# Rebalanced last two edge chunks with an earlier fetch, and a batched final combine on the Vector engine

A Trainium2 kernel in raw Bass, reviewed for correctness before it was run.

## The reference

~~~python
import numpy as np
import jax
import jax.numpy as jnp
def _softmax(x, axis=-1):
    return jax.nn.softmax(x, axis=axis)
def _gelu(x):
    return jax.nn.gelu(x, approximate=True)
def _silu(x):
    return jax.nn.silu(x)
def _sigmoid(x):
    return jax.nn.sigmoid(x)
def _layernorm(x, axis=-1, eps=1e-05):
    m = jnp.mean(x, axis=axis, keepdims=True)
    v = jnp.var(x, axis=axis, keepdims=True)
    return (x - m) / jnp.sqrt(v + eps)
def _scatter_add(tgt, idx, src, axis=0):
    return tgt.at[idx].add(src)
def _segment_sum(src, seg, n):
    return jax.ops.segment_sum(src, seg, n)
kernel_name = 'mk_gnn_preln_d1_gnn_r8_b2c915'
def setup_inputs(seed: int=0):
    np.random.seed(seed)
    _w = jnp.asarray
    def _rec_inputs():
        import jax
        import jax.numpy as jnp
        _gk = jax.random.key(seed)
        x = -0.000202 + 1 * jax.random.normal(jax.random.fold_in(_gk, 1), (6250, 128), jnp.float32)
        src = jax.random.randint(jax.random.fold_in(_gk, 2), (100000,), 0, 6250, jnp.int32)
        dst = jax.random.randint(jax.random.fold_in(_gk, 3), (100000,), 0, 6250, jnp.int32)
        _o = jnp.argsort(dst, stable=True)
        src = src[_o]
        dst = dst[_o]
        edge_attr_128 = 9.41057e-06 + 1 * jax.random.normal(jax.random.fold_in(_gk, 11), (100000, 128), jnp.float32)
        return (x, src, dst, edge_attr_128)
    x, src, dst, edge_attr_128 = _rec_inputs()
    def _L0_gnn_setup():
        import jax, jax.numpy as jnp
        import numpy as np
        ALPHA = 0.2
        N_NODES = 6250
        N_EDGES = 200000
        IN_F = 128
        OUT_F = 128
        key = jax.random.key(seed)
        k1, k2, k3, k4, k5 = jax.random.split(key, 5)
        x = jax.random.normal(k1, (N_NODES, IN_F), dtype=jnp.float32)
        edge = jax.random.randint(k2, (2, N_EDGES), 0, N_NODES, dtype=jnp.int64)
        edge_embed = jax.random.normal(k3, (N_EDGES, OUT_F), dtype=jnp.float32)
        a = jax.random.normal(k4, (OUT_F, IN_F + OUT_F), dtype=jnp.float32) * (1.414 * np.sqrt(2.0 / (OUT_F + IN_F + OUT_F)))
        a_2 = jax.random.normal(k5, (1, OUT_F), dtype=jnp.float32) * (1.414 * np.sqrt(2.0 / (1 + OUT_F)))
        return {'x': x, 'edge': edge, 'edge_embed': edge_embed, 'a': a, 'a_2': a_2}
    _L0_gnn_all = _L0_gnn_setup()
    _L0_gnn_in = {k: v for k, v in _L0_gnn_all.items() if k in ('a', 'a_2')}
    del _L0_gnn_all
    return {'x': x, 'src': src, 'dst': dst, 'edge_attr_128': edge_attr_128, 'L0_gnn_a': _L0_gnn_in['a'], 'L0_gnn_a_2': _L0_gnn_in['a_2']}
def reference(x, src, dst, edge_attr_128, L0_gnn_a, L0_gnn_a_2):
    import jax
    import jax.numpy as jnp
    def _L0_gnn_ref(x, edge, edge_embed, a, a_2):
        import jax, jax.numpy as jnp
        import numpy as np
        ALPHA = 0.2
        N_NODES = 6250
        N_EDGES = 200000
        IN_F = 128
        OUT_F = 128
        n_nodes = x.shape[0]
        src = edge[0]
        edge_h = jnp.concatenate([x[src], edge_embed], axis=1)
        edge_m = jnp.einsum('ef,of->eo', edge_h, a)
        powers = -jax.nn.leaky_relu(edge_m @ a_2[0], negative_slope=ALPHA)
        edge_e = jnp.exp(powers)
        e_rowsum = jax.ops.segment_sum(edge_e, src, num_segments=n_nodes)
        e_rowsum = jnp.where(e_rowsum == 0.0, 1e-12, e_rowsum)
        h_prime = jax.ops.segment_sum(edge_e[:, None] * edge_m, src, num_segments=n_nodes)
        return h_prime / e_rowsum[:, None]
    edge_index = jnp.stack([src, dst])
    h = jnp.maximum(_layernorm(x, axis=-1), 0.0)
    x = x + _L0_gnn_ref(h, edge_index, edge_attr_128, L0_gnn_a, L0_gnn_a_2)
    return x
_drawn_inputs = setup_inputs
def setup_inputs(seed=0):
    import zlib
    import numpy as np
    out = dict(_drawn_inputs(seed))
    spreads = {}
    factors = {}
    for name, (base, spread) in spreads.items():
        noise = np.random.default_rng([zlib.crc32(name.encode()), seed]).standard_normal(out[name].shape)
        drawn = base * np.exp(spread * noise) if base else spread * noise
        out[name] = jnp.asarray(drawn.astype(out[name].dtype))
    for name, factor in factors.items():
        out[name] = (out[name] * factor).astype(out[name].dtype)
    return out
~~~

## The kernel before

This version passed the check below.

Parts that the change does not touch are left out, as marked.

~~~python
from contextlib import ExitStack
import numpy as np
import concourse.bass as bass
from concourse import mybir
ALU = mybir.AluOpType
ACT = mybir.ActivationFunctionType
F32 = mybir.dt.float32
BF16 = mybir.dt.bfloat16
I16 = mybir.dt.int16
I32 = mybir.dt.int32
U32 = mybir.dt.uint32
AX_X = mybir.AxisListType.X
ENGINE = mybir.EngineType
P = 128
NODES, EDGES, FEAT = 6250, 100000, 128
EPS = 1e-5
SLOPE = 0.2
TINY = 1e-12
WINDOWS = -(-NODES // P)
BUCKETS = WINDOWS + 1
LAST_ROWS = NODES - (WINDOWS - 1) * P
COLS = EDGES // P
TAIL = EDGES - COLS * P
GT = 8
RG = 7
RT = GT * RG
ROUNDS = -(-(COLS + 1) // RT)
TILES = ROUNDS * RT
GROUPS = ROUNDS * RG
LAST_FULL = COLS - (GROUPS - 1) * GT
CHUNKS = [2, 4, 4, 3, 1]
assert sum(CHUNKS) == ROUNDS and RT >= BUCKETS - 1
FIRST = [sum(CHUNKS[:c]) for c in range(len(CHUNKS))]
STEP_ROUND = [FIRST[c] + c for c in range(len(CHUNKS))]
STEP_ROUNDS = ROUNDS + len(CHUNKS)
STEPS = STEP_ROUNDS * RG
MAXT = max(CHUNKS) * RT
SLOTS = 2 * RG
ROW = FEAT + 4
PROB, SRC = FEAT, FEAT + 1
SPAN = 9
ACT_PAIRS = 4
BB = 10
ADD_LAG = 2
PER_BANK = 3
NO_CHECK = "the table's entries are clamped on chip"
FETCH = 5
AHEAD = 4
BLOCKS = -(-TILES // P)
PLAN = [
    ("stats",), ("count", 0), ("rank", 0), ("nodes",), ("feed", 0, 1), ("feed", 1, 1), ("feed", 2, 12),
    ("count", 1), ("rank", 1), ("feed", 14, 12), ("count", 2), ("feed", 26, 4), ("rank", 2),
    ("feed", 30, 5), ("count", 3), ("rank", 3), ("feed", 35, 7), ("count", 4), ("rank", 4), ("feed", 42, 5),
    ("pairs", 0, 0, 3, 47, 4), ("pairs", 1, 0, 5, 59, 4), ("pairs", 2, 0, 5, 79, 3),
    ("pairs", 3, 0, 1, 94, 4), ("pairs", 3, 1, 4, 98, 0), ("pairs", 4, 0, 2, 98, 0),
]
def stretches(c, r0, r1):
    cuts = {r0, r1} | {r for r in (CHUNKS[c] - 1, CHUNKS[c]) if r0 < r < r1}
    if c == 0 and r0 == 0:
        cuts.add(1)
    cuts = sorted(cuts)
    return list(zip(cuts, cuts[1:]))
def run_feeds(engine, g0, n, feed_group):
    if n == 1:
        feed_group(g0)
    else:
        with engine.Fori(g0, g0 + n) as g:
            feed_group(g)
def run_pairs(engine, c, r0, r1, g0, per, step, feed_group):
    after = {(j + 1) * RG // per - 1: j for j in range(per)}
    for lo, hi in stretches(c, r0, r1):
        def body(r):
            for k in range(RG):
                step(c, r, k)
                if k in after:
                    feed_group(g0 - per * r0 + per * r + after[k])
        if hi - lo == 1:
            body(lo)
        else:
            with engine.Fori(lo, hi) as r:
                body(r)
def early(c):
    return 0 < c < len(CHUNKS) - 2
def hot_buffer(k):
    return 2 if k == RG - 1 else k % 2
def gnn_kernel(nc, x, src, edge_attr, a, a_2, out):
    ctx = ExitStack()
    with ctx:
        def sb(name, shape, dt):
            return ctx.enter_context(nc.sbuf_tensor(name, shape, dt))
        def sem(name):
            return ctx.enter_context(nc.semaphore(name))
        ordered = nc.dram_tensor("ordered_rows", [TILES * P, ROW], F32, kind="Internal").ap()
        self_part = nc.dram_tensor("self_part", [P, WINDOWS * ROW], F32, kind="Internal").ap()
        places = nc.dram_tensor("places", [TILES, P], BF16, kind="Internal").ap()
        feed = sb("feed", [P, SLOTS * GT * ROW], F32)
        back = sb("back", [P, SLOTS * GT * ROW], F32)
        acc = sb("acc", [P, (BUCKETS + SPAN - 1) * ROW], F32)
        node_id = sb("node_id", [P, BUCKETS * ROW], I16)
        table = sb("table", [65, (STEPS + ADD_LAG) * GT * 2], I32)
        hots = sb("hots", [P, 3 * GT, P], F32)
        dist = sb("dist", [P, ACT_PAIRS, P], BF16)
        place_rows = sb("place_rows", [P, RG, GT * P], BF16)
        place_hot = sb("place_hot", [P, GT * P], BF16)
        window = sb("window", [P, GT], F32)
        chosen = sb("chosen", [P, GT, BUCKETS], F32)
        score_parts = sb("score_parts", [P, 3, BUCKETS], BF16)
        score_rest = sb("score_rest", [P, BUCKETS], F32)
        src_row = sb("src_row", [P, TILES], I32)
        src16 = sb("src16", [P, TILES], I16)
        bucket = sb("bucket", [P, TILES], BF16)
        dest = sb("dest", [P, SLOTS * GT], U32)
        junk = sb("junk", [P, GT, P], F32)
        edge_w = sb("edge_w", [P, FEAT], F32)
        A2T = sb("A2T", [P, FEAT], F32)
        A1w = sb("A1w", [P, FEAT + 1], F32)
        ident = sb("ident", [P, P], F32)
        ident_bf = sb("ident_bf", [P, P], BF16)
        below = sb("below", [P, P], BF16)
        above = sb("above", [P, P], BF16)
        ones_bf = sb("ones_bf", [P, P], BF16)
        zeros = sb("zeros", [1, PER_BANK * (FEAT + 1)], BF16)
        lane = sb("lane", [P, 1], F32)
        bucket_no = sb("bucket_no", [P, BUCKETS], F32)
        bucket_no_bf = sb("bucket_no_bf", [P, BUCKETS], BF16)
        ends = sb("ends", [P, BUCKETS + 1], BF16)
        shift = sb("shift", [P, BUCKETS], F32)
        first_pair = sb("first_pair", [BUCKETS, 2], F32)
        first_pair_i = sb("first_pair_i", [BUCKETS, 1], I32)
        edge_score = sb("edge_score", [P, GT], F32)
        node_part = sb("node_part", [P, GT], F32)
        zed = sb("zed", [P, GT], F32)
        leaky = sb("leaky", [P, 2, GT], F32)
# ... lines 134 to 136 left out
        denom = sb("denom", [P, WINDOWS], F32)
        inv = sb("inv", [P, WINDOWS], F32)
        kept = sb("kept", [P, WINDOWS], F32)
        pair_no = sb("pair_no", [P, MAXT + RT], I16)
        psum_set = sb("psum_set", [65, MAXT + RT + GT], I16)
        half = back[:, :].bitcast(BF16)
        hot = half[:, 0:BUCKETS * MAXT]
        count = half[:, BUCKETS * MAXT:2 * BUCKETS * MAXT]
        f0 = BUCKETS * MAXT
        picked = back[:, f0:f0 + BB * MAXT]
        assert f0 + (BB + 1) * MAXT <= SLOTS * GT * ROW and BUCKETS % BB == 0 and RT < MAXT
        rank_i, part_a, part_b, part_c = (picked[:, n * MAXT:(n + 1) * MAXT].bitcast(I32) for n in range(4))
        row_win, row_tile, row_wrap = (picked[0:65, n * MAXT:(n + 2) * MAXT] for n in (4, 6, 8))
        started = back[0:BUCKETS, f0 + BB * MAXT:f0 + (BB + 1) * MAXT].bitcast(BF16)
        a_sb = hots[:, 14:16, :].rearrange("p c f -> p (c f)")
        a2_row = hots[0:1, 16, :]
        ones_row = hots[0:1, 17, :]
        a2_wide = hots[:, 18, :]
        place_bf = hots[:, 0:RG, :].bitcast(BF16).rearrange("p c f -> p (c f)")[:, 0:TILES]
        placeT = hots[:, 20:24, :].bitcast(BF16).rearrange("p c f -> p (c f)")[:, 0:BLOCKS * P]
        stats = feed[:, (SLOTS * GT - 3) * ROW:(SLOTS * GT - 3) * ROW + 6 * WINDOWS]
        psum = ctx.enter_context(nc.psum_tensor("psum", [P, 8 * 512], F32))
        psum_sets = psum[:, 0:6 * 512].rearrange("p (s b f) -> p s b f", s=2, b=3)
        SCORES, RANKS = 6, 7
        def bank(b, lo, n, rows=P):
            return psum[0:rows, b * 512 + lo:b * 512 + lo + n]
        names = """x_loaded a_loaded src_loaded pool_set released landed fed vec hots_done ends_done shift_done picks_done picks_added
            started_done pairs_done table_done place_made placeT_done placeT_copied place_stored
            weights_step weights_copied stats_done mean_done var_done std_done rstd_done centred_done
            centredT_done centredT_copied self_done self_copied self_saved parts_done acc_zero
            edge_dots place_hot_done window_copied selected zed_done node_scores leaky_done prob_done tagged act_hot dve_hot dist_done
            step_done acc_done inv_done scaled_done scaledT_done scaledT_copied out_ready self_added result_done
            final_loaded stored""".split()
        (x_loaded, a_loaded, src_loaded, pool_set, released, landed, fed, vec, hots_done, ends_done, shift_done, picks_done, picks_added,
         started_done, pairs_done, table_done, place_made, placeT_done, placeT_copied, place_stored,
         weights_step, weights_copied, stats_done, mean_done, var_done, std_done, rstd_done, centred_done,
         centredT_done, centredT_copied, self_done, self_copied, self_saved, parts_done, acc_zero,
         edge_dots, place_hot_done, window_copied, selected, zed_done, node_scores, leaky_done, prob_done, tagged, act_hot, dve_hot, dist_done,
         step_done, acc_done, inv_done, scaled_done, scaledT_done, scaledT_copied, out_ready, self_added, result_done,
         final_loaded, stored) = (sem(n) for n in names)
        load_sem = [sem(f"load{k}") for k in range(RG)]
        place_sem = [sem(f"place{k}") for k in range(RG)]
        scattered = [sem(f"scattered{k}") for k in range(RG)]
        back_sem = [sem(f"back{k}") for k in range(RG)]
        feed_g = feed[:, :].rearrange("p (g r) -> p g r", r=GT * ROW)
        back_g = back[:, :].rearrange("p (g r) -> p g r", r=GT * ROW)
        edge_cols = edge_attr[0:COLS * P, :].rearrange("(p t) f -> p t f", t=COLS)
        ordered_g = ordered.rearrange("(g p u) r -> g p (u r)", p=P, u=GT)
        acc_w = acc[:, :].rearrange("p (w r) -> p w r", r=ROW)
        fin_x = feed[:, WINDOWS * ROW:2 * WINDOWS * ROW].rearrange("p (w r) -> p w r", r=ROW)
        stage = hots[:, 0:RG, :]
        stageT = hots[:, RG:2 * RG, :]
        def x_windows(dst):
            whole = x[0:(WINDOWS - 1) * P, :].rearrange("(w p) f -> p w f", p=P)
            return ((dst[:, 0:WINDOWS - 1, 0:FEAT], whole),
                    (dst[0:LAST_ROWS, WINDOWS - 1, 0:FEAT], x[(WINDOWS - 1) * P:NODES, :]))
        HOT, PRODUCT, ADD = 0, 32, 64
        LAST_WIN, LAST_SLOT = (BUCKETS - 1) * ROW, (SLOTS * GT - 1) * ROW
        MOST = {HOT: (LAST_WIN, LAST_SLOT), PRODUCT: (LAST_SLOT, 5 * 512 + (PER_BANK - 1) * (FEAT + 1)),
                ADD: (LAST_WIN, LAST_SLOT)}
        def load_pairs(engine, S, what, lo, n):
            got = []
            for at in range(2 * lo, 2 * (lo + n), 10):
                _, vals = nc.values_load_multi_w_load_instructions(
                    table[what:what + 1, bass.ds(S * (2 * GT) + at, min(10, 2 * (lo + n) - at))], engines=[engine],
                    min_val=0, max_val=max(MOST[what]), skip_runtime_bounds_check_because=NO_CHECK)
                got += vals
            first, second = (
                [nc.s_assert_within(v, 0, most, skip_runtime_bounds_check_because=NO_CHECK) for v in got[e::2]]
                for e, most in enumerate(MOST[what]))
            return first, second
        def step_no(c, r, k):
            return (STEP_ROUND[c] + r) * RG + k
        def row_tags(slot):
            return feed_g[:, bass.ds(slot, 1), :].rearrange("p g (u r) -> p (g u) r", r=ROW)
        block = ctx.enter_context(nc.Block())
        @block.sync
        def _(sp):
            def load(g, slot, k):
                sp.dma_start(row_tags(slot)[:, :, 0:FEAT], edge_cols[:, bass.ds(g * GT, GT), :])\
                  .then_inc(load_sem[k], 16)
            def load_places(g, k):
                rows = places[bass.ds(g * GT, GT), :].rearrange("(a t) p -> a (t p)", a=1)
                sp.dma_start(place_rows[:, k, :], rows.to_broadcast([P, GT * P])).then_inc(place_sem[k], 16)
            sp.dma_start(src_row[:, 0:COLS], src[0:COLS * P].rearrange("(p t) -> p t", t=COLS)).then_inc(src_loaded, 16)
            sp.wait_ge(pool_set, 1)
            sp.dma_start(src_row[0:TAIL, COLS:COLS + 1],
                         src[COLS * P:EDGES].rearrange("(p t) -> p t", t=1)).then_inc(src_loaded, 16)
            for dst, part in x_windows(acc_w):
                if dst.shape[0] < P:
                    sp.wait_ge(pool_set, 3)
                sp.dma_start(dst, part).then_inc(x_loaded, 16)
            for k in range(RG):
                load(k, k, k)
            sp.wait_ge(placeT_copied, BLOCKS)
            for b in range(BLOCKS):
                n = min(P, TILES - b * P)
                sp.dma_start(places[b * P:b * P + n, :], placeT[0:n, b * P:(b + 1) * P]).then_inc(place_stored, 16)
            sp.wait_ge(place_stored, 16 * BLOCKS)
            for k in range(AHEAD):
                load_places(k, k)
            def pass_on(r, k, first, last=False):
# ... lines 239 to 242 left out
                if last and k + AHEAD >= RG:
                    return
                if not first or k + AHEAD >= RG:
                    sp.wait_ge(leaky_done, g + AHEAD - RG + 1)
# ... lines 247 to 274 left out
            sp.wait_ge(back_sem[RG - 1], 16 * ROUNDS)
            sp.dma_start(feed[:, 0:WINDOWS * ROW], self_part).then_inc(final_loaded, 16)
            for dst, part in x_windows(fin_x):
                sp.dma_start(dst, part).then_inc(final_loaded, 16)
            out_w = out[0:(WINDOWS - 1) * P, :].rearrange("(w p) f -> p w f", p=P)
            for i in range(WINDOWS // RG):
                sp.wait_ge(result_done, RG * (i + 1))
                n = RG if i < WINDOWS // RG - 1 else RG - 1
                sp.dma_start(out_w[:, RG * i:RG * i + n, :], fin_x[:, RG * i:RG * i + n, 0:FEAT]).then_inc(stored, 16)
            sp.dma_start(out[(WINDOWS - 1) * P:NODES, :], fin_x[0:LAST_ROWS, WINDOWS - 1, 0:FEAT]).then_inc(stored, 16)
            sp.wait_ge(stored, 16 * (WINDOWS // RG + 1))
        @block.gpsimd
        def _(pool):
# ... lines 288 to 318 left out
            pool.iota(psum_set[:, (MAXT + RT) // (2 * GT) * 2 * GT:], [[3 * 512, (GT + (MAXT + RT) % (2 * GT)) // GT], [0, GT]],
                      base=0, channel_multiplier=0, allow_small_or_imprecise_dtypes=True).then_inc(pool_set, 1)
            tags = feed[:, :].rearrange("p (n r) -> p n r", r=ROW)
            pool.memset(tags[:, :, FEAT:ROW], 0.0).then_inc(pool_set, 1)
            pool.iota(node_id[:, :], [[P, BUCKETS], [1, ROW]], base=0, channel_multiplier=0,
                      allow_small_or_imprecise_dtypes=True).then_inc(pool_set, 1)
            def scatter_round(r, parity):
                for k in range(RG):
# ... lines 327 to 331 left out
                    for u in range(GT):
                        n = slot * GT + u
                        pool.indirect_dma_start(
                            out=ordered, out_offset=bass.IndirectOffsetOnAxis(ap=dest[:, n:n + 1], axis=0),
                            in_=feed[:, n * ROW:(n + 1) * ROW], in_offset=None,
                        ).then_inc(scattered[k], 16)
            scatter_round(0, 0)
# ... lines 339 to 343 left out
        def _(act):
# ... lines 345 to 398 left out
            def scattered_chunk(c):
                for q in range(RG):
                    act.wait_ge(scattered[q], 16 * GT * (FIRST[c] + CHUNKS[c]))
            def start_chunk(c):
                if early(c):
                    return
                if c == 0:
                    act.wait_ge(table_done, len(CHUNKS))
                    act.wait_ge(pool_set, 25)
                else:
# ... lines 409 to 412 left out
            def step(c, r, k):
                S, n = step_no(c, r, k), CHUNKS[c]
                wins, slots = load_pairs(ENGINE.Activation, S, HOT, 0, ACT_PAIRS)
                later = not isinstance(S, int) or S >= 2
                if later:
                    act.wait_ge(step_done, S - 1)
                if isinstance(r, int) and r == n and c + 1 < len(CHUNKS) and early(c + 1) and 1 <= k <= FETCH:
                    if k == 1:
                        scattered_chunk(c + 1)
# ... lines 422 to 436 left out
            for what, *at in PLAN:
                if what == "stats":
                    nodes()
                elif what == "feed":
                    run_feeds(act, *at, feed_group)
                elif what == "pairs":
                    if at[1] == 0:
                        start_chunk(at[0])
# ... lines 445 to 455 left out
        def _(pe):
# ... lines 457 to 477 left out
            def pick_sums(c, i):
                tiles = CHUNKS[c] * RT
                first = isinstance(i, int) and i == 0
                for k in range(BB):
# ... lines 482 to 485 left out
            def table_sums(c):
                npairs = CHUNKS[c] * RT + RT
                pe.wait_ge(started_done, c + 1)
                pe.matmul(bank(RANKS, P, npairs, 65), ones_bf[0:BUCKETS, 0:65], started[:, 0:npairs],
# ... lines 490 to 508 left out
            def step(c, r, k):
                S = step_no(c, r, k)
# ... lines 511 to 516 left out
                for u in range(GT):
                    if u == 0:
                        pe.wait_ge(act_hot, ACT_PAIRS * (S + 1))
                    if u == ACT_PAIRS:
                        pe.wait_ge(dve_hot, (GT - ACT_PAIRS) * (S + 1))
                    last = pe.matmul(psum[:, bass.ds(outs[u], FEAT + 1)], hots[:, hot_buffer(k) * GT + u, :],
                                     back[:, bass.ds(slots[u], FEAT + 1)], start=False, stop=u == GT - 1,
                                     skip_group_check=True)
                last.then_inc(step_done, 1)
            for what, *at in PLAN:
# ... lines 527 to 545 left out
                elif what == "nodes":
                    pe.wait_ge(parts_done, 1)
                    look_up(0)
                elif what == "feed":
                    run_feeds(pe, *at, feed_group)
                elif what == "pairs":
                    run_pairs(pe, *at, step, feed_group)
            pe.wait_ge(acc_done, STEPS)
            def last_products(i):
                for k in range(RG):
                    pe.wait_ge(scaled_done, RG * i + k + 1)
                    if not isinstance(i, int) or i > 0:
                        pe.wait_ge(result_done, RG * (i - 1) + k + 1)
                    pe.transpose(bank(k, 0, P), stage[:, k, :], ident[:, :]).then_inc(scaledT_done, 1)
                for k in range(RG):
                    pe.wait_ge(scaledT_copied, RG * i + k + 1)
                    pe.matmul(bank(k, P, P), stageT[:, k, :], A2T[:, :], start=True, stop=True).then_inc(out_ready, 1)
            last_products(0)
            with pe.Fori(1, WINDOWS // RG) as i:
                last_products(i)
        @block.vector
        def _(dve):
# ... lines 568 to 583 left out
            def count_chunk(c):
                t0, tiles = FIRST[c] * RT, CHUNKS[c] * RT
                flat = BUCKETS * tiles
                shape = [P, BUCKETS, tiles]
                dve.tensor_tensor(hot[:, 0:flat].rearrange("p (b t) -> p b t", t=tiles),
                                  bucket[:, t0:t0 + tiles].rearrange("p (a t) -> p a t", a=1).to_broadcast(shape),
                                  bucket_no_bf[:, :].rearrange("p (b a) -> p b a", a=1).to_broadcast(shape),
                                  ALU.is_equal).then_inc(hots_done, 1)
                dve.wait_ge(hots_done, c + 1)
                done(dve.tensor_tensor_scan(count[:, 0:flat], hot[:, 0:flat], hot[:, 0:flat], 0.0, ALU.add, ALU.max))
                by_bucket = count[:, 0:flat].rearrange("p (b t) -> p b t", t=tiles)
                dve.tensor_copy(ends[:, 1:BUCKETS + 1], by_bucket[:, :, tiles - 1]).then_inc(ends_done, 1)
            def rank_chunk(c):
                t0, tiles = FIRST[c] * RT, CHUNKS[c] * RT
                dve.wait_ge(shift_done, c + 1)
                done(dve.tensor_scalar(shift[:, :], bank(RANKS, 0, BUCKETS), -1.0, None, ALU.add))
                for b in range(BUCKETS):
                    n, k, at = c * BUCKETS + b, b % BB, slice(b * tiles, (b + 1) * tiles)
                    if n >= BB:
                        dve.wait_ge(picks_added, n - BB + 1)
                    dve.scalar_tensor_tensor(out=picked[:, k * tiles:(k + 1) * tiles], in0=count[:, at],
                                             scalar=shift[:, b:b + 1], in1=hot[:, at],
                                             op0=ALU.add, op1=ALU.mult).then_inc(picks_done, 1)
                dve.wait_ge(picks_added, (c + 1) * BUCKETS)
                ri, pa, pb, pc = (v[:, 0:tiles] for v in (rank_i, part_a, part_b, part_c))
# ... lines 609 to 617 left out
                done(dve.tensor_tensor(pa, pa, pc, ALU.bitwise_or))
                done(dve.tensor_scalar(src_row[:, t0:t0 + tiles], pa, float(FIRST[c] * RT * P), None, ALU.add))
                npairs = tiles + RT
                fp = first_pair
                done(dve.tensor_copy(first_pair_i[:, :], bank(RANKS, 64, 1, BUCKETS)))
                done(dve.tensor_scalar(first_pair_i[:, :], first_pair_i[:, :], low, None, ALU.arith_shift_right))
                done(dve.tensor_copy(fp[:, 0:1], first_pair_i[:, :]))
                done(dve.tensor_scalar(fp[:, 1:2], fp[:, 0:1], float(tiles - 1), lane[0:BUCKETS, :], ALU.min, ALU.add))
                dve.tensor_scalar(started[:, 0:npairs], pair_no[0:BUCKETS, 0:npairs], fp[:, 1:2], None, ALU.is_ge)\
                   .then_inc(started_done, 1)
                dve.wait_ge(pairs_done, c + 1)
                win, tile, wrap = (v[:, 0:npairs] for v in (row_win, row_tile, row_wrap))
                done(dve.tensor_scalar(win, bank(RANKS, P, npairs, 65), -1.0, None, ALU.add))
                done(dve.tensor_tensor(tile, pair_no[0:65, 0:npairs], win, ALU.subtract))
                done(dve.tensor_scalar(tile, tile, float(tiles - 1), float((FIRST[c] % 2) * RT), ALU.min, ALU.add))
                for _ in range((tiles + RT - 1) // (SLOTS * GT)):
                    done(dve.tensor_scalar(wrap, tile, float(SLOTS * GT), float(-SLOTS * GT), ALU.is_ge, ALU.mult))
                    done(dve.tensor_tensor(tile, tile, wrap, ALU.add))
                s0 = STEP_ROUND[c] * RG
                pairs = table[:, s0 * 2 * GT:(s0 * GT + npairs) * 2].rearrange("q (n e) -> q n e", e=2)
                steps = win.rearrange("q (s n) -> q s n", n=GT)
                since = tile.rearrange("q (s n) -> q s n", n=GT)
                s1 = s0 + npairs // GT
                adds = table[ADD:ADD + 1, (s0 + ADD_LAG) * 2 * GT:(s1 + ADD_LAG) * 2 * GT]\
                    .rearrange("q (s n) -> q s n", n=2 * GT)
                own = pairs[ADD:ADD + 1].rearrange("q (s n) e -> q s n e", n=GT)
                taken = slice(1, 1 + GT - ACT_PAIRS)
                row = float(ROW)
                dve.tensor_scalar(pairs[HOT:HOT + 1, :, 0], win[HOT:HOT + 1], row, None, ALU.mult).then_inc(vec, 1)
                dve.tensor_scalar(pairs[HOT:HOT + 1, :, 1], tile[HOT:HOT + 1], row, None, ALU.mult).then_inc(vec, 1)
                dve.tensor_scalar(pairs[PRODUCT:PRODUCT + 1, :, 0], tile[PRODUCT:PRODUCT + 1], row, None, ALU.mult)\
                   .then_inc(vec, 1)
                dve.tensor_scalar(adds[:, :, 0], steps[ADD:ADD + 1, :, 0], row, None, ALU.mult).then_inc(vec, 1)
                dve.tensor_scalar(own[:, :, taken, 0], steps[ADD:ADD + 1, :, ACT_PAIRS:], row, None, ALU.mult)\
                   .then_inc(vec, 1)
                dve.tensor_scalar(own[:, :, taken, 1], since[ADD:ADD + 1, :, ACT_PAIRS:], row, None, ALU.mult)\
                   .then_inc(vec, 1)
                made[0] += 6
                dve.wait_ge(vec, made[0])
                dve.wait_ge(pool_set, 23)
                done(dve.tensor_tensor(since, steps, steps[:, :, 0:1].to_broadcast([65, npairs // GT, GT]), ALU.subtract))
                done(dve.tensor_scalar(adds[:, :, 1], since[ADD:ADD + 1, :, GT - 1], row, None, ALU.mult))
                wide = FEAT + 1
                done(dve.tensor_scalar(wrap, tile, float(PER_BANK), float(512 - PER_BANK * wide), ALU.is_ge, ALU.mult))
                done(dve.tensor_scalar(win, tile, float(2 * PER_BANK), float(512 - PER_BANK * wide), ALU.is_ge, ALU.mult))
                done(dve.tensor_tensor(wrap, wrap, win, ALU.add))
                done(dve.tensor_tensor(wrap, wrap, psum_set[:, (s0 % 2) * GT:(s0 % 2) * GT + npairs], ALU.add))
                done(dve.scalar_tensor_tensor(out=wrap, in0=tile, scalar=float(wide), in1=wrap, op0=ALU.mult, op1=ALU.add))
                dve.tensor_copy(pairs[PRODUCT:PRODUCT + 1, :, 1], wrap[PRODUCT:PRODUCT + 1]).then_inc(table_done, 1)
                dve.wait_ge(table_done, c + 1)
            def node_stats():
# ... lines 669 to 673 left out
                both = stats.rearrange("p (w s) -> p w s", s=6)
                mean, var, half_gap = moments[:, :, 0], moments[:, :, 1], kept[:, :]
                dve.tensor_tensor(mean, both[:, :, 1], both[:, :, 4], ALU.add).then_inc(vec, 1)
                dve.tensor_tensor(half_gap, both[:, :, 1], both[:, :, 4], ALU.subtract).then_inc(vec, 1)
                dve.tensor_tensor(var, both[:, :, 2], both[:, :, 5], ALU.add).then_inc(vec, 1)
                made[0] += 3
                dve.wait_ge(vec, made[0])
                done(dve.tensor_scalar(mean, mean, -0.5, None, ALU.mult))
                done(dve.tensor_scalar(half_gap, half_gap, 0.5, None, ALU.mult))
                done(dve.tensor_tensor(half_gap, half_gap, half_gap, ALU.mult))
                dve.scalar_tensor_tensor(out=var, in0=var, scalar=1.0 / FEAT, in1=half_gap, op0=ALU.mult,
                                         op1=ALU.add).then_inc(var_done, 1)
                dve.wait_ge(std_done, 1)
                dve.reciprocal(rstd[:, :], rstd[:, :]).then_inc(rstd_done, 1)
# ... lines 688 to 697 left out
            def start_group(g):
# ... lines 699 to 703 left out
                for u in range(GT):
                    dve.scalar_tensor_tensor(out=junk[:, u, :],
                                             in0=feed[:, bass.ds((slot * GT + u) * ROW, FEAT)],
                                             scalar=1.0, in1=edge_w[:, :], op0=ALU.mult, op1=ALU.mult,
                                             accum_out=edge_score[:, u:u + 1]).then_inc(edge_dots, 1)
            def end_group(g):
                dve.wait_ge(node_scores, g + 1)
                dve.wait_ge(window_copied, g + 1)
                for u in range(GT):
                    dve.scalar_tensor_tensor(out=chosen[:, u, :], in0=bucket_no[:, :], scalar=window[:, u:u + 1],
                                             in1=bank(SCORES, u * BUCKETS, BUCKETS), op0=ALU.is_equal, op1=ALU.mult,
                                             accum_out=node_part[:, u:u + 1]).then_inc(selected, 1)
                dve.wait_ge(selected, (g + 1) * GT)
                dve.wait_ge(edge_dots, (g + 1) * GT)
                if not isinstance(g, int) or g > 0:
                    dve.wait_ge(leaky_done, g)
                dve.tensor_tensor(zed[:, :], node_part[:, :], edge_score[:, :], ALU.add).then_inc(zed_done, 1)
                dve.wait_ge(zed_done, g + 1)
                if not isinstance(g, int) or g > 1:
                    dve.wait_ge(prob_done, g - 1)
                dve.scalar_tensor_tensor(out=leaky[:, bass.ds(g % 2, 1), :].rearrange("p a t -> p (a t)"),
                                         in0=zed[:, :], scalar=SLOPE, in1=zed[:, :],
                                         op0=ALU.mult, op1=ALU.max).then_inc(leaky_done, 1)
            def feed_group(g):
                end_group(g)
                if not isinstance(g, int) or g < GROUPS - 1:
                    start_group(g + 1)
            def add_step(S, first_win, others):
# ... lines 732 to 737 left out
                    if not isinstance(S, int) or S > 0:
                        dve.wait_ge(acc_done, S)
                with dve.If(others >= PER_BANK * ROW):
                    wait()
                    dve.tensor_tensor(sums[:, 1:], sums[:, 1:], new[:, 1:], ALU.add)
                wait()
                dve.tensor_tensor(sums[:, 0], sums[:, 0], new[:, 0], ALU.add).then_inc(acc_done, 1)
            def step(c, r, k):
                S = step_no(c, r, k)
                lag = not isinstance(S, int) or S >= ADD_LAG
                if isinstance(S, int) and S == 0:
                    dve.wait_ge(self_saved, 16)
                    dve.memset(acc[:, :], 0.0).then_inc(acc_zero, 1)
                    dve.wait_ge(acc_zero, 1)
                    dve.wait_ge(pool_set, 25)
                skip = 0 if lag else 1
                wins, slots = load_pairs(ENGINE.DVE, S, ADD, skip, 1 + GT - ACT_PAIRS - skip)
                if lag:
                    add_step(S - ADD_LAG, wins.pop(0), slots.pop(0))
                if not isinstance(r, int) or r < CHUNKS[c]:
                    dve.wait_ge(back_sem[k], 16 * (FIRST[c] + r + 1))
                for u in range(ACT_PAIRS, GT):
                    dve.tensor_scalar(hots[:, hot_buffer(k) * GT + u, :], node_id[:, bass.ds(wins[u - ACT_PAIRS], P)],
                                      back[:, bass.ds(slots[u - ACT_PAIRS] + SRC, 1)], None, ALU.is_equal)\
                       .then_inc(dve_hot, 1)
            for what, *at in PLAN:
                if what == "count":
                    count_chunk(at[0])
                elif what == "rank":
                    rank_chunk(at[0])
                elif what == "stats":
                    node_stats()
                elif what == "nodes":
                    nodes()
                elif what == "feed":
                    run_feeds(dve, *at, feed_group)
                elif what == "pairs":
                    run_pairs(dve, *at, step, feed_group)
            for S in range(STEPS - ADD_LAG, STEPS):
                (first,), (others,) = load_pairs(ENGINE.DVE, S + ADD_LAG, ADD, 0, 1)
                add_step(S, first, others)
            dve.wait_ge(acc_done, STEPS)
            total = acc_w[:, 0:WINDOWS, PROB]
            done(dve.tensor_scalar(denom[:, :], total, 0.0, TINY, ALU.is_equal, ALU.mult))
            done(dve.tensor_tensor(denom[:, :], denom[:, :], total, ALU.add))
            dve.reciprocal(inv[:, :], denom[:, :]).then_inc(inv_done, 1)
            dve.wait_ge(inv_done, 1)
            done(dve.tensor_tensor(kept[:, :], total, inv[:, :], ALU.mult))
            dve.wait_ge(final_loaded, 48)
            with dve.Fori(0, WINDOWS // RG) as i:
                for k in range(RG):
                    w = RG * i + k
                    xw = feed[:, bass.ds((WINDOWS + w) * ROW, FEAT)]
                    dve.scalar_tensor_tensor(out=xw, in0=feed[:, bass.ds(w * ROW, FEAT)],
                                             scalar=kept[:, bass.ds(w, 1)], in1=xw, op0=ALU.mult,
                                             op1=ALU.add).then_inc(self_added, 1)
                for k in range(RG):
                    w = RG * i + k
                    xw = feed[:, bass.ds((WINDOWS + w) * ROW, FEAT)]
                    dve.wait_ge(out_ready, w + 1)
                    dve.wait_ge(self_added, w + 1)
                    dve.tensor_tensor(xw, xw, bank(k, P, P), ALU.add).then_inc(result_done, 1)
_INS = [("x", F32), ("src", I32), ("edge_attr_128", F32), ("L0_gnn_a", F32), ("L0_gnn_a_2", F32)]
def kernel(x, src, dst, edge_attr_128, L0_gnn_a, L0_gnn_a_2):
    import concourse.bacc as bacc
    from concourse.bass_utils import run_bass_kernel_spmd
    nc = bacc.Bacc("TRN2", target_bir_lowering=False, num_devices=1, dynamic_dma_scratch_size=8192)
    given = {"x": x, "src": src, "edge_attr_128": edge_attr_128, "L0_gnn_a": L0_gnn_a, "L0_gnn_a_2": L0_gnn_a_2}
    arrays, args = {}, []
    for name, dt in _INS:
        arr = np.ascontiguousarray(given[name])
        arrays[f"in_{name}"] = arr
        args.append(nc.dram_tensor(f"in_{name}", arr.shape, dt, kind="ExternalInput").ap())
    args.append(nc.dram_tensor("out_0", (NODES, FEAT), F32, kind="ExternalOutput").ap())
    gnn_kernel(nc, *args)
    r = run_bass_kernel_spmd(nc, [arrays], core_ids=[0])
    return r.results[0]["out_0"]
~~~

## The change

The change evens out the last two chunks (two rounds each instead of three and one), so chunk 3 is fully scattered early enough to be fetched during chunk 2's closing step round. `PLAN` is rewritten so the remaining feeds finish one round before chunk 4 starts. In the final stage, the per-window Vector instructions become three wide ones per group of seven windows. These multiply the self part by its kept share, add it to x, and add seven PSUM banks in one read.

~~~diff
--- before.py
+++ after.py
@@ -27,9 +27,9 @@
 ROUNDS = -(-(COLS + 1) // RT)
 TILES = ROUNDS * RT
 GROUPS = ROUNDS * RG
 LAST_FULL = COLS - (GROUPS - 1) * GT
-CHUNKS = [2, 4, 4, 3, 1]
+CHUNKS = [2, 4, 4, 2, 2]
 assert sum(CHUNKS) == ROUNDS and RT >= BUCKETS - 1
 FIRST = [sum(CHUNKS[:c]) for c in range(len(CHUNKS))]
 STEP_ROUND = [FIRST[c] + c for c in range(len(CHUNKS))]
 STEP_ROUNDS = ROUNDS + len(CHUNKS)
@@ -51,9 +51,9 @@
     ("stats",), ("count", 0), ("rank", 0), ("nodes",), ("feed", 0, 1), ("feed", 1, 1), ("feed", 2, 12),
     ("count", 1), ("rank", 1), ("feed", 14, 12), ("count", 2), ("feed", 26, 4), ("rank", 2),
     ("feed", 30, 5), ("count", 3), ("rank", 3), ("feed", 35, 7), ("count", 4), ("rank", 4), ("feed", 42, 5),
     ("pairs", 0, 0, 3, 47, 4), ("pairs", 1, 0, 5, 59, 4), ("pairs", 2, 0, 5, 79, 3),
-    ("pairs", 3, 0, 1, 94, 4), ("pairs", 3, 1, 4, 98, 0), ("pairs", 4, 0, 2, 98, 0),
+    ("pairs", 3, 0, 1, 94, 3), ("pairs", 3, 1, 2, 97, 1), ("pairs", 3, 2, 3, 98, 0), ("pairs", 4, 0, 3, 98, 0),
 ]
 def stretches(c, r0, r1):
     cuts = {r0, r1} | {r for r in (CHUNKS[c] - 1, CHUNKS[c]) if r0 < r < r1}
     if c == 0 and r0 == 0:
@@ -79,9 +79,9 @@
         else:
             with engine.Fori(lo, hi) as r:
                 body(r)
 def early(c):
-    return 0 < c < len(CHUNKS) - 2
+    return 0 < c < len(CHUNKS) - 1
 def hot_buffer(k):
     return 2 if k == RG - 1 else k % 2
 def gnn_kernel(nc, x, src, edge_attr, a, a_2, out):
     ctx = ExitStack()
@@ -183,8 +183,10 @@
         edge_cols = edge_attr[0:COLS * P, :].rearrange("(p t) f -> p t f", t=COLS)
         ordered_g = ordered.rearrange("(g p u) r -> g p (u r)", p=P, u=GT)
         acc_w = acc[:, :].rearrange("p (w r) -> p w r", r=ROW)
         fin_x = feed[:, WINDOWS * ROW:2 * WINDOWS * ROW].rearrange("p (w r) -> p w r", r=ROW)
+        fin_self = feed[:, 0:WINDOWS * ROW].rearrange("p (w r) -> p w r", r=ROW)
+        last_banks = psum[:, 0:RG * 512].rearrange("p (k f) -> p k f", f=512)[:, :, P:2 * P]
         stage = hots[:, 0:RG, :]
         stageT = hots[:, RG:2 * RG, :]
         def x_windows(dst):
             whole = x[0:(WINDOWS - 1) * P, :].rearrange("(w p) f -> p w f", p=P)
@@ -784,20 +786,16 @@
             dve.wait_ge(inv_done, 1)
             done(dve.tensor_tensor(kept[:, :], total, inv[:, :], ALU.mult))
             dve.wait_ge(final_loaded, 48)
             with dve.Fori(0, WINDOWS // RG) as i:
-                for k in range(RG):
-                    w = RG * i + k
-                    xw = feed[:, bass.ds((WINDOWS + w) * ROW, FEAT)]
-                    dve.scalar_tensor_tensor(out=xw, in0=feed[:, bass.ds(w * ROW, FEAT)],
-                                             scalar=kept[:, bass.ds(w, 1)], in1=xw, op0=ALU.mult,
-                                             op1=ALU.add).then_inc(self_added, 1)
-                for k in range(RG):
-                    w = RG * i + k
-                    xw = feed[:, bass.ds((WINDOWS + w) * ROW, FEAT)]
-                    dve.wait_ge(out_ready, w + 1)
-                    dve.wait_ge(self_added, w + 1)
-                    dve.tensor_tensor(xw, xw, bank(k, P, P), ALU.add).then_inc(result_done, 1)
+                mine, whole = (v[:, bass.ds(RG * i, RG), 0:FEAT] for v in (fin_self, fin_x))
+                share = kept[:, bass.ds(RG * i, RG)].rearrange("p (w a) -> p w a", a=1).to_broadcast([P, RG, FEAT])
+                dve.tensor_tensor(mine, mine, share, ALU.mult).then_inc(self_added, 1)
+                dve.wait_ge(self_added, 2 * i + 1)
+                dve.tensor_tensor(whole, whole, mine, ALU.add).then_inc(self_added, 1)
+                dve.wait_ge(out_ready, RG * i + RG)
+                dve.wait_ge(self_added, 2 * i + 2)
+                dve.tensor_tensor(whole, whole, last_banks, ALU.add).then_inc(result_done, RG)
 _INS = [("x", F32), ("src", I32), ("edge_attr_128", F32), ("L0_gnn_a", F32), ("L0_gnn_a_2", F32)]
 def kernel(x, src, dst, edge_attr_128, L0_gnn_a, L0_gnn_a_2):
     import concourse.bacc as bacc
     from concourse.bass_utils import run_bass_kernel_spmd
~~~

## The check

The check is the build for the chip, then a run in the instruction-level simulator with its race detector on. The run must end, and the outputs must be finite and agree with the reference within bounds. The ways it can end:

A. it passes
B. a data race: two accesses to the same memory (SBUF, PSUM or DRAM) that nothing orders, a PSUM bank conflict among them
C. a semaphore race: a wait that different increments can meet, or an increment or clear that is not ordered with a wait and can change what the wait sees
D. deadlock or hang: instructions wait on each other for ever, whether the build finds the cycle, the simulator stops, or the run times out
E. NaN or inf turns up in an output or on the way
F. wrong values: finite, but they differ from the reference by more than the check allows
G. a read of memory that was never written or still holds another tile's data, or an access out of bounds
H. the build refuses the kernel: no space, an operand or instruction that the hardware rules do not allow, or a check of the builder such as low-precision accumulation
I. the chip stops the program with an error

## The review, before the run

**Chunk arithmetic.** `FIRST` becomes [0,2,6,10,12] and `STEP_ROUND` [0,3,8,13,16]. `MAXT` stays 224 and `STEPS` stays 133, so no buffer changes size. A two-round chunk has 112 tiles and 168 pairs, which is 21 steps or three rounds. `PLAN` covers rounds 0, 1, 2 of chunk 3 and 0..2 of chunk 4. Chunk 0 already had this shape.

**Feeds.** `pairs 2` ends at group 93, `(3,0,1,94,3)` feeds 94 to 96, and `(3,1,2,97,1)` feeds 97 at k=6. Each group is fed once. Group 97 is still a Python int, so the `g < GROUPS - 1` guard works. With `per` 0, `RG // per` is never evaluated.

**Early fetch of chunk 3.** At step (2,4,1) the Scalar engine waits for `scattered[q]` to reach 16·8·12, meaning every group up to 83. Groups up to 89 have been fed by then, a margin of six. The existing chunk 1 to 2 hand-over has only five (74 against 69). No cycle is visible. Later scatters on the same semaphores were already possible at that older hand-over, which passed.

**`back` reuse.** Early fetches fill slots 0..4, which held groups 14..18 of chunk 2. The lag is at most 49 pairs, so the steps still open at (2,4,1) read groups 21 and above, in slots 7..13. `act.wait_ge(step_done, S - 1)` bounds what is open. Inside a chunk, a fetch five ahead overwrites group s-9, while open steps reach no lower than s-8. Chunk 4 starts at an even round, so its first fetches use slots 0..4. The tail of chunk 3 reads slots 7..13. `back_sem` targets use `FIRST[c] + r + 1` and remain consecutive.

**Tables.** s0 for chunk 4 is 112, so its parity is even. The `psum_set` offset and the tile offset `(FIRST[c] % 2) * RT` both follow the new values. The largest tile is 111, inside 112 slots. Rank 4 still precedes feed 42, well before chunk 4's first group, 84.

**Final combine, shapes.** `mine` and `whole` are [128,7,128] with row step 132. `share` is [128,7,1] broadcast to the same shape. The last window range ends at 42+7=49, equal to `WINDOWS`. `last_banks` takes columns 128..255 of banks 0..6, the same place as `bank(k, P, P)`. The Trainium skill's "PSUM — Partial Sum Buffer" allows VectorE one tensor input from PSUM, and there is only one here. "Advanced Engine Details and Errata" says one instruction may read several banks, and `add_step` already does so.

**Final combine, order.** `self_added` rises by two per trip. The waits for 2i+1 and 2i+2 cover the read-after-write on `mine` and on `whole`. `out_ready >= RG*i + RG` means all seven products are finished, and those products needed `scaledT_copied`, so the Scalar copies of that trip are over too. The next transposes wait for `result_done >= RG*(i-1)+k+1`. That count now jumps by seven after the wide add, so no PE write meets the seven-bank read. Neither side needs the other's later trip. Sync waits for `RG*(i+1)`, reached exactly at the end of trip i, and the next trip writes other windows.

**Uninitialised data and numerics.** Rows 106..127 of window 48 hold old finite feed data, as before, and are not stored. The multiply and add are still fp32, only no longer in one instruction.

**Least trusted place.** `.then_inc(result_done, RG)` is the only visible compute increment other than 1. "Trainium Kernel Development and Optimization" lists compute increments as 1. If the builder enforced that, the build would refuse the kernel. `then_inc` takes a value, however, and all waits are `>=`, so the count works. Left-out Scalar lines could also depend on the old `self_added` total of 49. It looks like a private ordering semaphore for the Vector engine, but that cannot be confirmed from the visible lines.

Chances: A 0.79, B 0.04, C 0.04, D 0.04, E 0.01, F 0.02, G 0.01, H 0.04, I 0.01.

Forecast: A.

## The result

The version passed the check.

## Which parts matter

Each of these was run through the same check:

- the change without its part at lines 31 to 31 (from `CHUNKS = [2, 4, 4, 3, 1]`) of the kernel before: was refused by the build ("IndexError: For AP AP { tensor: Py(0x7f059c616d40), offset: Int(0), ap: BoxedI64Pairs([[135168, 98], [1056, 128], [1, 1056]]), const_val: None, runtime_checks: RuntimeChecks(None), dep_tracking_offset: None }, index DynSlice(start=RuntimeValue(val=BinaryOp(left=RuntimeValue(val=BinaryOp(left=RuntimeValue(val=BinaryOp(left=RuntimeValue(val=RegisterHandles(handles=(RegisterHandle(name="Activation_Activation_run_pairs_fori_10528_i_snap_10531", engine=Activation),)), min_val=1, max_val=2, guaranteed_mod_val=0, out_of_modulus=1), right=RuntimeValue(val=13, mi")
- the change without its part at lines 788 to 799 (from `for k in range(RG):`) of the kernel before: passed the check

## Why

**The chunk sizes and the plan belong together, and a run decides this.** Without the `CHUNKS` part the build was refused with an `IndexError`. The failing index is built from a Scalar-engine loop register of range 1 to 2 and the constant 13, into a view of 98 groups of 128 rows of 1056 values. That view has the shape of `ordered_g`.

The old list `[2, 4, 4, 3, 1]` gives `FIRST[4]` = 13. The new entry `("pairs", 4, 0, 3, 98, 0)` then splits at cuts {0, 1, 3}, because `CHUNKS[c]` is 1. The stretch (1, 3) becomes a `Fori` over rounds 1 and 2. Round 14 times `RG` = 7 is group 98, one past the end.

With `[2, 4, 4, 2, 2]` the cuts are {0, 1, 2, 3}. Every round of chunk 4 is a plain Python round, and round 2 can be recognised as the one with nothing to fetch. The fetch line itself is left out, so its exact expression is inferred from the tool text.

**Early fetch of chunk 3.** At step (2,4,1) the Scalar engine waits for `16 * GT * (FIRST[c] + CHUNKS[c])`, which is 12 rounds, or groups 0 to 83. `pairs 2` starts at group 79 with three groups per round, after k = 1, 3 and 6. `feed_group` has therefore reached group 90 by then, and groups up to 89 have been fed, a margin of six. With the old three-round chunk 3 the same early wait would have needed group 90, one more than had been fed (not run in that form).

**Reuse of `back`.** Chunk 3 starts at group 70, which is slot 0, so the five early fetches write slots 0 to 4. `act.wait_ge(step_done, S - 1)` leaves no step before S-1 open. At (2,4,1) step S-1 starts at pair 224 of its chunk. It trails by at most 49 tiles, so it reads tile 175 or later, which is slot 7 or higher. A fetch that began several rounds earlier would have met live slots (not run).

**The batched final combine.** Trip i waits `dve.wait_ge(out_ready, RG * i + RG)` before one instruction reads seven banks, so all seven products have landed. The Tensor engine's next transposes wait for `result_done` at `RG * (i - 1) + k + 1`. The wide add raises that count by seven only when it ends, so no write meets the read.

Had the add incremented by one, the transpose with i = 1, k = 1 would have waited for 2. The holder, the Vector engine in its second trip, would have stood at `out_ready` 14, which only later Tensor-engine products can supply. That would hang (not run). `self_added` counts 1 and 2 in the first trip, which the waits `2 * i + 1` and `2 * i + 2` match.

The version without this part also passed, so the schedule change does not depend on the batching. The full pass shows that the build and simulator accept `.then_inc(result_done, RG)`, and that no left-out line needs `self_added` to exceed 14.

**Not settled.** The batched combine was not run without the schedule change. What, if anything, keeps later scatters from helping to meet the `scattered` wait lies in left-out lines; the race detector's silence is the only evidence shown. No timing is shown, so whether either part makes the kernel faster is open.

## On a chip

The skill page that the review cites on semaphores lists compute increments of 1, and an increment of 7 on a Vector instruction is shown here only in the simulator. The seven-bank read is allowed by the cited errata page, but no chip run of this kernel is shown, and neither is any timing.

## The review in hindsight

The forecast was right. The deciding steps were the count of groups fed before (2,4,1), the slot arithmetic for `back`, and the match between the jump of seven on `result_done` and the Tensor engine's waits.

The two doubts it kept open were the increment by `RG` and a possible hidden use of `self_added`'s old total of 49. The pass closes both as far as the simulator goes. The review checked the new plan against the new chunk sizes but did not try the plan against the old ones, the pairing that the build refused.

## What to carry to other kernels

When a hand-written schedule is tied to a list of sizes, re-derive every loop split from the new sizes. A split that turns a plain round into a runtime loop can widen an index range past its tensor, as the build showed here. When several small instructions become one wide one, carry the group size into its wait, and either into its increment, if an increment above 1 is known to be allowed there, or into the consumers' thresholds; then check each consumer's threshold against the new count.
